# A change to a kernel

A Trainium2 kernel in raw Bass for eight cores. Each change is traced through the code before it is run; then its result is given, and at the end why.

## The inputs

From the reference program:

~~~python
kernel_name = 'mk_sandwich_d2_jaxref_1024_82a218'
~~~

The reference program's inputs, by name, type and shape, before any split over the cores:

~~~text
L0_attn_x: float32 [16, 2048, 1024]
L0_attn_ln1_w: float32 [1024]
L0_attn_ln1_b: float32 [1024]
L0_attn_ln2_w: float32 [1024]
L0_attn_ln2_b: float32 [1024]
L0_attn_time_decay: float32 [1024]
L0_attn_time_first: float32 [1024]
L0_attn_time_mix_k: float32 [1, 1, 1024]
L0_attn_time_mix_v: float32 [1, 1, 1024]
L0_attn_time_mix_r: float32 [1, 1, 1024]
L0_attn_w_key: float32 [1024, 1024]
L0_attn_w_value: float32 [1024, 1024]
L0_attn_w_recept: float32 [1024, 1024]
L0_attn_w_output: float32 [1024, 1024]
L0_attn_f_time_mix_k: float32 [1, 1, 1024]
L0_attn_f_time_mix_r: float32 [1, 1, 1024]
L0_attn_f_w_key: float32 [1024, 4096]
L0_attn_f_w_recept: float32 [1024, 1024]
L0_attn_f_w_value: float32 [4096, 1024]
L0_ffn_W_r: float32 [1024, 1024]
L0_ffn_W_k: float32 [1024, 1024]
L0_ffn_W_v: float32 [1024, 1024]
L0_ffn_mu_r: float32 [1024]
L0_ffn_mu_k: float32 [1024]
L1_attn_w_qkv: float32 [1024, 3072]
L1_attn_w_out: float32 [1024, 1024]
L1_ffn_W_r: float32 [1024, 1024]
L1_ffn_W_k: float32 [1024, 1024]
L1_ffn_W_v: float32 [1024, 1024]
L1_ffn_mu_r: float32 [1024]
L1_ffn_mu_k: float32 [1024]
~~~

## The kernel

This version passes the check below. Parts that the changes do not touch are left out, as marked.

~~~python
import contextlib
import numpy as np
import concourse.bass as bass
import concourse.mybir as mybir
F32 = mybir.dt.float32
BF16 = mybir.dt.bfloat16
AF = mybir.ActivationFunctionType
ALU = mybir.AluOpType
D = 1024
EPS = 1e-5
class Signal:
    def __init__(self, nc, stack, name):
        self.h = stack.enter_context(nc.semaphore(name))
        self.n = 0
        self.b = 0
    def up(self, by=1):
        self.n += by
        return self.h
class Tables:
    def __init__(self):
        self.now = None
    def use(self, a, name):
        if self.now != name:
            a.preload_act_table_set(name)
            self.now = name
class Signals:
    NAMES = (
        "ident",
        "w_ld0", "w_ld1", "w_ld2", "w_ld3", "w_cast", "prm",
        "x_ld0", "x_ld1", "c_ld0", "c_ld1", "r_ld",
        "st0", "st1", "st2", "st3",
        "bn", "var", "std", "lnr", "ybf", "tp", "yt", "aff",
# ... lines 33 to 39 stand in the diff
        self.every = [Signal(nc, stack, n) for n in self.NAMES]
        for n, s in zip(self.NAMES, self.every):
            self.__setattr__(n, s)
    def new_stage(self):
        for s in self.every:
            s.b = s.n
        return [(s.h, s.n) for s in self.every if s.n > 0]
def stage_entry(e, stand):
    for h, n in stand:
        e.wait_ge(h, n)
def ln_vector(v, S, xs, st, ag, ve, nb, k):
    nt = len(xs)
    for i, x in enumerate(xs):
        v.bn_stats(st[:, 12 * i:12 * i + 6], x[:, 0:512]).then_inc(S.bn.up(), 1)
        v.bn_stats(st[:, 12 * i + 6:12 * i + 12], x[:, 512:1024]).then_inc(S.bn.up(), 1)
    v.wait_ge(S.bn.h, S.bn.n)
    for i in range(nt):
        v.bn_aggr(ag[:, 2 * i:2 * i + 2], st[:, 12 * i:12 * i + 12]).then_inc(S.bn.up(), 1)
    v.wait_ge(S.bn.h, S.bn.n)
    v.tensor_scalar(ve, ag[:, 1:2 * nt:2], EPS, None, ALU.add).then_inc(S.var.up(), 1)
    v.wait_ge(S.std.h, S.std.b + k + 1)
    v.reciprocal(ve, ve).then_inc(S.bn.up(), 1)
    v.wait_ge(S.bn.h, S.bn.n)
    v.scalar_tensor_tensor(nb, ag[:, 0:2 * nt:2], -1.0, ve, ALU.mult, ALU.mult).then_inc(S.lnr.up(), 1)
def ln_root(a, S, ve, k):
    S.tables.use(a, "sqrt_and_others")
    a.wait_ge(S.var.h, S.var.b + k + 1)
    a.activation(ve, ve, AF.Sqrt).then_inc(S.std.up(), 1)
    a.wait_ge(S.lnr.h, S.lnr.b + k + 1)
def rows(ap):
    return ap.rearrange("(r p) c -> r p c", p=128)
def stats_rows(v, S, x, st, i):
    v.bn_stats(st[:, 12 * i:12 * i + 6], x[0]).then_inc(S.bn.up(), 1)
    v.bn_stats(st[:, 12 * i + 6:12 * i + 12], x[1]).then_inc(S.bn.up(), 1)
def stats_end(v, S, st, ag, nm, nt):
    v.wait_ge(S.bn.h, S.bn.n)
    for i in range(nt):
        v.bn_aggr(ag[:, 2 * i:2 * i + 2], st[:, 12 * i:12 * i + 12]).then_inc(S.bn.up(), 1)
    v.wait_ge(S.bn.h, S.bn.n)
    v.tensor_scalar(nm, ag[:, 0:2 * nt:2], -1.0, None, ALU.mult).then_inc(S.var.up(), 1)
def stats_vector(v, S, xs, st, ag, nm, k):
    nt = len(xs)
    if k >= 2:
        v.wait_ge(S.std.h, S.std.b + (2 + nt) * (k - 1))
    for i, x in enumerate(xs):
        stats_rows(v, S, x, st, i)
    stats_end(v, S, st, ag, nm, nt)
def stats_scalar(a, S, ag, nm, ve, nb, eps, nt, k):
# ... lines 88 to 91 left out
    a.activation(ve, ve, AF.Exp, scale=-0.5).then_inc(S.std.up(), 1)
# ... lines 93 to 96 left out
def halves(x):
    return (x[:, 0:512], x[:, 512:1024])
MEM0 = 16800
def stage_mixer(nc, block, S, ident, x_in, mT, w_key, w_value, w_recept, prm_d):
    stand = S.new_stage()
    mem = contextlib.ExitStack()
    CH = 256
    NCH = 8
    def sb(name, shape, dt):
        return mem.enter_context(nc.sbuf_tensor("A" + name, shape, dt))
    wts = [sb(n, [128, 8, 1024], BF16) for n in ("wk", "wv", "wr")]
    wk, wv, wr = wts
    prm = sb("prm", [128, 8, 8], F32)
    eu8 = sb("eu8", [128, 8], F32)
    dk8 = sb("dk8", [128, 8], F32)
    yT = sb("yT", [128, 8, 2049], BF16)
    ybf = sb("ybf", [128, 4, 1024], BF16)
    xt = sb("xt", [128, 2, 4, 1024], F32)
    st = sb("st", [128, 2, 48], F32)
    ag = sb("ag", [128, 2, 8], F32)
    ve = sb("ve", [128, 2, 4], F32)
    nb = sb("nb", [128, 2, 4], F32)
    diff = sb("diff", [128, CH], BF16)
    mix = sb("mix", [128, 2, 8, CH], BF16)
# ... lines 121 to 129 left out
    pT = [mem.enter_context(nc.psum_tensor(f"ApT{i}", [128, 8, 128], BF16)) for i in range(2)]
    pM = [mem.enter_context(nc.psum_tensor(f"ApM{i}", [128, 512], F32)) for i in range(4)]
    mem.close()
    x_rows = rows(x_in)
    m_rows = mT.rearrange("(a p) t -> a p t", p=128)
    xld = (S.x_ld0, S.x_ld1)
# ... lines 136 to 369 left out
def stage_wout(nc, block, S, x_in, mT, z_out, w_output):
    stand = S.new_stage()
    mem = contextlib.ExitStack()
    def sb(name, shape, dt):
        return mem.enter_context(nc.sbuf_tensor("F" + name, shape, dt))
    wo = sb("wo", [128, 8, 1024], BF16)
    mTc = sb("mTc", [128, 2, 8, 512], BF16)
    xt = sb("xt", [128, 2, 4, 1024], F32)
    zt = sb("zt", [128, 2, 4, 1024], F32)
    st = sb("st", [128, 2, 48], F32)
    ag = sb("ag", [128, 2, 8], F32)
    ve = sb("ve", [128, 2, 4], F32)
    nb = sb("nb", [128, 2, 4], F32)
    pA = [mem.enter_context(nc.psum_tensor(f"FpA{i}", [128, 512], F32)) for i in range(2)]
    mem.close()
    x_rows, z_rows = rows(x_in), rows(z_out)
    m_rows = mT.rearrange("(a p) t -> p a t", p=128)
    xld = (S.x_ld0, S.x_ld1)
    mld = (S.c_ld0, S.c_ld1)
    zst = (S.st0, S.st1)
    def sync(e):
        stage_entry(e, stand)
        def load(u):
# ... lines 393 to 400 left out
        for u in range(8):
            if u < 7:
                load(u + 1)
            for i in range(4):
                e.wait_ge(S.res.h, S.res.b + u * 8 + 2 * i + 2)
                e.dma_start(out=z_rows[u * 4 + i], in_=zt[:, u % 2, i, :]).then_inc(zst[u % 2].up(16), 16)
        e.wait_ge(zst[0].h, zst[0].n)
        e.wait_ge(zst[1].h, zst[1].n)
    def vector(v):
        stage_entry(v, stand)
        for u in range(8):
            pr = u % 2
            v.wait_ge(xld[pr].h, xld[pr].b + 64 * (u // 2 + 1))
            ln_vector(v, S, [xt[:, pr, i, :] for i in range(4)], st[:, pr], ag[:, pr], ve[:, pr], nb[:, pr], u)
            for g in range(8):
                mt, nh = g // 2, g % 2
                v.wait_ge(S.r_ps.h, S.r_ps.b + u * 8 + g + 1)
                v.wait_ge(S.ybf.h, S.ybf.b + u * 4 + mt + 1)
                zz = zt[:, pr, mt, nh * 512:nh * 512 + 512]
                v.tensor_add(zz, zz, pA[g % 2][:]).then_inc(S.res.up(), 1)
    def scalar(a):
        stage_entry(a, stand)
        for u in range(8):
# ... lines 424 to 427 left out
            for i in range(4):
                a.activation(zt[:, pr, i, :], xt[:, pr, i, :], AF.Identity, bias=nb[:, pr, i:i + 1],
                             scale=ve[:, pr, i:i + 1]).then_inc(S.ybf.up(), 1)
    def gpsimd(g):
        stage_entry(g, stand)
        for j in range(8):
            g.dma_start(out=wo[:, j, :], in_=w_output[j * 128:j * 128 + 128, :]).then_inc(S.p_ld0.up(16), 16)
    def tensor(t):
        stage_entry(t, stand)
        t.wait_ge(S.p_ld0.h, S.p_ld0.b + 8 * 16)
        for u in range(8):
            pr = u % 2
            t.wait_ge(mld[pr].h, mld[pr].b + 16 * (u // 2 + 1))
            for g in range(8):
                mt, nh = g // 2, g % 2
                if u * 8 + g >= 2:
                    t.wait_ge(S.res.h, S.res.b + u * 8 + g - 1)
                for dt in range(8):
                    ins = t.matmul(pA[g % 2][:], mTc[:, pr, dt, mt * 128:mt * 128 + 128],
                                   wo[:, dt, nh * 512:nh * 512 + 512], start=(dt == 0), stop=(dt == 7))
                ins.then_inc(S.r_ps.up(), 1)
    block.sync(sync)
    block.vector(vector)
# ... lines 451 to 719 stand in the diff
    block.scalar(scalar)
    block.gpsimd(gpsimd)
    block.tensor(tensor)
class CmixMem:
    def __init__(self, nc, P, w_at):
        def at(name, off, shape, dt):
            return nc.alloc_sbuf_tensor_at(P + name, shape, dt, offset=MEM0 + off)
        self.w = [at(n, off, [128, 8, 1024], BF16) for n, off in zip(("wr", "wk", "wv"), w_at)]
        self.mixk = at("mixk", 32768, [128, 2, 8, 512], BF16)
        self.mixr = at("mixr", 49152, [128, 8, 512], BF16)
        self.act = at("act", 57344, [128, 8, 512], BF16)
        self.sr = at("sr", 81920, [128, 4, 1024], F32)
        self.outf = at("outf", 98304, [128, 4, 1024], F32)
        self.xt = at("xt", 114688, [128, 4, 1024], F32)
        self.ybf = at("ybf", 180736, [128, 4, 1024], BF16)
        self.yT = at("yT", 188928, [128, 8, 513], BF16)
        self.diff = at("diff", 197152, [128, 2, 512], BF16)
        self.xr = at("xr", 199200, [128, 2, 1024], F32)
        self.st = at("st", 207392, [128, 2, 48], F32)
        self.ag = at("ag", 207776, [128, 2, 8], F32)
        self.nm = at("nm", 207840, [128, 2, 4], F32)
        self.ve = at("ve", 207872, [128, 2, 4], F32)
        self.nb = at("nb", 207904, [128, 2, 4], F32)
        self.mur = at("mur", 207936, [128, 8], F32)
        self.muk = at("muk", 207968, [128, 8], F32)
# ... lines 745 to 754 stand in the diff
    pT = [mem.enter_context(nc.psum_tensor(P + f"pT{i}", [128, 8, 128], BF16)) for i in range(2)]
    pG = [mem.enter_context(nc.psum_tensor(P + f"pG{i}", [128, 512], F32)) for i in range(3)]
    pK = [mem.enter_context(nc.psum_tensor(P + f"pK{i}", [128, 512], F32)) for i in range(3)]
    mem.close()
    wr, wk, wv = M.w
    x_rows, o_rows = rows(x_in), rows(x_out)
    xld = (S.c_ld0, S.c_ld1)
    NS = 8
    norms = ["in0", "in1"]
    for p in range(NS):
        if p + 2 < NS:
            norms.append(f"in{p + 2}")
        norms.append(f"out{p}")
    def sync(e):
        stage_entry(e, stand)
        e.dma_start(out=M.mur[:], in_=mu_d[0]).then_inc(S.prm.up(16), 16)
        e.dma_start(out=M.muk[:], in_=mu_d[1]).then_inc(S.prm.up(16), 16)
        def load(q):
            if q > 0:
                e.wait_ge(S.ybf.h, S.ybf.b + 4 * q)
            for i in range(4):
                e.dma_start(out=M.xt[:, i, :], in_=x_rows[q * 4 + i]).then_inc(S.x_ld0.up(16), 16)
        def again(q, i):
            r = q * 4 + i
            if r >= 2:
                e.wait_ge(S.res.h, S.res.b + r - 1)
            e.dma_start(out=M.xr[:, i % 2, :], in_=x_rows[r]).then_inc(xld[i % 2].up(16), 16)
        def store(q, i):
            e.wait_ge(S.res.h, S.res.b + q * 4 + i + 1)
            e.dma_start(out=o_rows[q * 4 + i], in_=M.outf[:, i, :]).then_inc(S.st0.up(16), 16)
# ... lines 785 to 798 left out
        e.wait_ge(S.st0.h, S.st0.n)
    def vector(v):
        stage_entry(v, stand)
        v.memset(M.zero[:], 0.0).then_inc(S.step.up(), 1)
        v.memset(M.eps[:], EPS).then_inc(S.step.up(), 1)
        def norm_in(q):
            k = norms.index(f"in{q}")
            v.wait_ge(S.x_ld0.h, S.x_ld0.b + 64 * (q + 1))
            stats_vector(v, S, [halves(M.xt[:, i, :]) for i in range(4)], M.st[:, k % 2], M.ag[:, k % 2],
                         M.nm[:, k % 2], k)
        def mixes(q, cb):
# ... lines 810 to 827 left out
        for cb in range(8):
            mixes(0, cb)
        for p in range(NS):
            if p + 2 < NS:
                norm_in(p + 2)
            for dt in range(8):
# ... lines 834 to 836 left out
                ru = M.relu[:, dt % 2, :]
# ... lines 838 to 842 left out
            for g in range(8):
                mt, nh = g // 2, g % 2
# ... lines 845 to 860 left out
        def root(name):
            k = norms.index(name)
            a.wait_ge(S.ybf.h, S.ybf.n)
            a.wait_ge(S.oln.h, S.oln.n)
            ve, nb = M.ve[:, k % 2], M.nb[:, k % 2]
            stats_scalar(a, S, M.ag[:, k % 2], M.nm[:, k % 2], ve, nb, M.eps, 4, k)
            return ve, nb
        def norm_in(q):
            ve, nb = root(f"in{q}")
            if q > 0:
                a.wait_ge(S.tp.h, S.tp.b + 8 * q)
            for i in range(4):
                a.activation(M.ybf[:, i, :], M.xt[:, i, :], AF.Identity, bias=nb[:, i:i + 1],
                             scale=ve[:, i:i + 1]).then_inc(S.ybf.up(), 1)
# ... lines 875 to 910 left out
        ve, nb = root(f"out{NS - 1}")
        for i in range(4):
            out(i, ve, nb)
    def gpsimd(g):
        stage_entry(g, stand)
        prefetch(g)
        for r in range(4 * NS):
            i = r % 4
            g.wait_ge(S.oln.h, S.oln.b + r + 1)
            g.wait_ge(xld[i % 2].h, xld[i % 2].b + 16 * (r // 2 + 1))
            g.tensor_add(M.outf[:, i, :], M.outf[:, i, :], M.xr[:, i % 2, :]).then_inc(S.res.up(), 1)
# ... lines 922 to 984 left out
        def at(name, off, shape, dt):
            return nc.alloc_sbuf_tensor_at("L" + name, shape, dt, offset=MEM0 + off)
# ... lines 987 to 990 left out
        self.xt = at("xt", 98816, [128, 2, 4, 1024], F32)
        self.wqkv = at("wqkv", 131584, [128, 8, 3072], BF16)
# ... lines 993 to 997 left out
        self.yT = at("yT", 180736, [128, 2, 8, 512], BF16)
        self.wout = at("wout", 180736, [128, 8, 1024], BF16)
        self.ybf = at("ybf", 197120, [128, 4, 1024], BF16)
        self.oL = at("oL", 197120, [128, 2, 1024], BF16)
        self.dsb = at("dsb", 201216, [128, 2, 512], F32)
        self.st = at("st", 205312, [128, 2, 48], F32)
        self.ag = at("ag", 205696, [128, 2, 8], F32)
        self.ve = at("ve", 205760, [128, 2, 4], F32)
        self.nb = at("nb", 205792, [128, 2, 4], F32)
        self.nm = at("nm", 205824, [128, 2, 4], F32)
        self.eps = at("eps", 205856, [128, 1], F32)
# ... lines 1009 to 1011 left out
def load_wqkv(g, S, M, wqkv_d):
    for part, sig in ((1024, S.p_ld0), (0, S.p_ld1), (2048, S.p_ld2)):
        for a in range(8):
            g.dma_start(out=M.wqkv[:, a, part:part + 1024],
                        in_=wqkv_d[a * 128:a * 128 + 128, part:part + 1024]).then_inc(sig.up(16), 16)
def stage_qkv(nc, block, S, ident, s, M, x_in):
    stand = S.new_stage()
    mem = contextlib.ExitStack()
    N = f"L{s}"
    pT = [mem.enter_context(nc.psum_tensor(N + f"pT{i}", [128, 8, 128], BF16)) for i in range(2)]
    pQ = [mem.enter_context(nc.psum_tensor(N + f"pQ{i}", [128, 512], F32)) for i in range(6)]
    mem.close()
    x_rows = x_in.rearrange("(s i g) d -> s g i d", s=2, g=4)
    xld = (S.x_ld0, S.x_ld1)
    wld = (S.p_ld0, S.p_ld1, S.p_ld2)
    xt, ybf, yT = M.xt, M.ybf, M.yT
    st, ag, nm, ve, nb = M.st, M.ag, M.nm, M.ve, M.nb
    def sync(e):
        stage_entry(e, stand)
        for g in range(4):
            if g >= 2:
                e.wait_ge(S.ybf.h, S.ybf.b + 4 * (g - 1))
            for i in range(4):
                e.dma_start(out=xt[:, g % 2, i, :],
                            in_=x_rows[s, g, i * 128:i * 128 + 128, :]).then_inc(xld[g % 2].up(16), 16)
# ... lines 1037 to 1070 left out
        def turned(g):
            for cb in range(8):
                a.wait_ge(S.tp.h, S.tp.b + g * 8 + cb + 1)
                a.copy(yT[:, g % 2, cb, :],
                       pT[cb % 2][:, 0:4, :].rearrange("p a q -> p (a q)")).then_inc(S.yt.up(), 1)
# ... lines 1076 to 1135 left out
def stage_attn(nc, block, S, ident, s, M, x_in, x_out, wout_d, prefetch):
    stand = S.new_stage()
    mem = contextlib.ExitStack()
    N = f"L{s}D"
    psc = [mem.enter_context(nc.psum_tensor(N + f"psc{i}", [128, 2, 512], F32)) for i in range(2)]
    poR = [mem.enter_context(nc.psum_tensor(N + f"poR{i}", [128, 512], F32)) for i in range(2)]
    poD = [mem.enter_context(nc.psum_tensor(N + f"poD{i}", [128, 512], F32)) for i in range(2)]
# ... lines 1143 to 1145 left out
    x_rows = x_in.rearrange("(s i g) d -> s g i d", s=2, g=4)
    o_rows = x_out.rearrange("(s i g) d -> s g i d", s=2, g=4)
# ... lines 1148 to 1151 left out
    xld = (S.x_ld0, S.x_ld1, S.c_ld0, S.c_ld1)
    ost = (S.o_st0, S.o_st1, S.o_st2, S.o_st3)
# ... lines 1154 to 1198 left out
        def turned(p):
            it, hp = pairs[p]
            for kind in range(2):
                v.wait_ge(S.ot.h, S.ot.b + 2 * p + kind + 1)
                to = M.odg[:, it % 2, kind, :, hp * 130:hp * 130 + 130].rearrange("p i (b c) -> p b i c", c=65)
                v.tensor_copy(to, poB[kind][:, 0:528].rearrange("p (b i c) -> p b i c", b=2, c=66)[:, :, :, 0:65]
                              ).then_inc(S.og.up(), 1)
# ... lines 1206 to 1215 left out
        for p, (it, hp) in enumerate(pairs):
# ... lines 1217 to 1242 left out
        for it in range(4):
# ... lines 1244 to 1267 left out
        for it in range(4):
# ... lines 1269 to 1286 left out
        for it in range(4):
# ... lines 1288 to 1297 left out
    def tensor(t):
# ... lines 1299 to 1330 left out
        def values(n):
# ... lines 1332 to 1334 left out
            po = poD if j < 4 else poR
# ... lines 1336 to 1349 left out
        def turn(p):
# ... lines 1351 to 1375 left out
        def turn4(it):
            for cb in range(8):
# ... lines 1378 to 1382 left out
                else:
                    t.wait_ge(S.yt.h, S.yt.b + q // 8 * 4 + q % 8 - 4 + 1)
                for ib in range(4):
                    t.wait_ge(S.o3.h, S.o3.b + (it * 4 + ib) * 2 + 2)
                    ins = t.transpose(poB[cb % 2][:, ib * 128:ib * 128 + 128],
                                      M.osum[:, it * 4 + ib, cb * 128:cb * 128 + 128], ident[:])
                ins.then_inc(S.tp.up(), 1)
        turn4(0)
        t.wait_ge(S.p_ld3.h, S.p_ld3.n)
        for it in range(4):
            t.wait_ge(S.aff.h, S.aff.b + it * 4 + 4)
            t.wait_ge(S.yt.h, S.yt.b + it * 4 + 4)
            for mt in range(4):
# ... lines 1396 to 1398 left out
                if r >= 3:
                    t.wait_ge(S.oln.h, S.oln.b + 2 * (r - 2))
# ... lines 1401 to 1404 left out
                ins.then_inc(S.r_ps.up(), 1)
# ... lines 1406 to 1411 left out
def _ap(nc, n, sh, dt=F32, kind="ExternalInput"):
    return nc.dram_tensor(n, sh, dt, kind=kind).ap()
def build_fused():
    nc = bass.Bass("TRN2", target_bir_lowering=False)
    x_in = _ap(nc, "x_in", [4096, 1024])
# ... lines 1417 to 1419 left out
    p1p = [_ap(nc, n, [128, 8]) for n in ("ln1w", "ln1b", "tmk", "tmv", "tmr", "td", "tf")]
    wo = _ap(nc, "wo", [1024, 1024])
    fwk = _ap(nc, "fwk", [1024, 4096])
    frc = _ap(nc, "frc", [1024, 1024])
    fwv = _ap(nc, "fwv", [4096, 1024])
    p2p = [_ap(nc, n, [128, 8]) for n in ("ln2w", "ln2b", "ftmk", "ftmr")]
    g_w = [_ap(nc, n, [1024, 1024]) for n in ("g_wrT", "g_wkT", "g_wvT")]
    g_mu = [_ap(nc, n, [128, 8]) for n in ("g_mur", "g_muk")]
    h_w = [_ap(nc, n, [1024, 1024]) for n in ("h_wrT", "h_wkT", "h_wvT")]
    h_mu = [_ap(nc, n, [128, 8]) for n in ("h_mur", "h_muk")]
    wqkv = _ap(nc, "wqkv", [1024, 3072])
    wout = _ap(nc, "wout", [1024, 1024])
# ... lines 1432 to 1438 stand in the diff
    x3 = _ap(nc, "x3", [4096, 1024], F32, kind="Internal")
    stack = contextlib.ExitStack()
    S = Signals(nc, stack)
    ident = stack.enter_context(nc.sbuf_tensor("ident", [128, 128], BF16))
    with nc.Block() as block:
        @block.gpsimd
        def _(g):
            g.memset(ident[:], 0.0).then_inc(S.ident.up(), 1)
            g.wait_ge(S.ident.h, 1)
            g.affine_select(out=ident[:], in_=ident[:], compare_op=ALU.not_equal, fill=1.0, base=0,
# ... lines 1449 to 1463 stand in the diff
                       (lambda g: load_cmix(g, S, H, h_w)) if s else (lambda g: load_wqkv(g, S, M, wqkv)))
        stage_cmix(nc, block, S, ident, "H", H, x3, out, h_w, h_mu, lambda g: None)
    stack.close()
    return nc
def _pack8(v):
    return np.ascontiguousarray(np.asarray(v, np.float32).reshape(8, 128).T)
def _cc(a):
    return np.ascontiguousarray(np.asarray(a, np.float32))
def kernel(**inp):
    NCORES = 8
    x = np.asarray(inp["L0_attn_x"], np.float32)
# ... lines 1475 to 1506 left out
    res = run_bass_kernel_spmd(
# ... lines 1508 to 1512 left out
~~~

## The check

Each version is built for the chip and then run in the instruction-level simulator with its race detector on. The run must end, and the outputs must be finite and agree with the reference within bounds. A version can fail by a data race, a semaphore race, a deadlock, NaN or inf, wrong values, a read of memory that it has not written, or a refusal by the build. The simulator fills memory that was never written with NaN and refuses most reads of bytes that still belong to an earlier tile.

## Change 1, to the kernel above

~~~diff
--- before.py
+++ after.py
@@ -33,7 +33,8 @@
         "dif", "mix", "k_ps", "k_ev", "v_ps", "v_ev", "r_ps", "r_ev",
         "rl", "act", "omul", "oln", "res", "step",
         "scan", "den", "rden", "mt",
-        "vt", "vaug", "vdil", "p_ld0", "p_ld1", "p_ld2", "p_ld3", "p_ld4", "p_ld5", "p_ld6", "p_ld7", "o_st0", "o_st1", "o_st2", "o_st3", "po_d", "sc", "pt", "po", "ob", "ot", "og", "scl", "ol", "o3",
+        "vt", "vaug", "vdil", "p_ld0", "p_ld1", "p_ld2", "p_ld3", "p_ld4", "p_ld5", "p_ld6", "p_ld7", "p_ld8", "p_ld9", "p_ld10", "p_ld11", "p_ld12", "p_ld13",
+        "z_ld0", "z_ld1", "a_ld0", "a_ld1", "o_st0", "o_st1", "o_st2", "o_st3", "po_d", "sc", "pt", "po", "ob", "ot", "og", "scl", "ol", "o3",
     )
     def __init__(self, nc, stack):
         self.tables = Tables()
@@ -451,269 +452,338 @@
     block.scalar(scalar)
     block.gpsimd(gpsimd)
     block.tensor(tensor)
-def stage_fkey(nc, block, S, ident, z_in, actT, srf, fwk_d, frc_d, prm_d):
+class FfnMem:
+    def __init__(self, nc):
+        def at(name, off, shape, dt):
+            return nc.alloc_sbuf_tensor_at("F" + name, shape, dt, offset=MEM0 + off)
+        self.fk = at("fk", 0, [128, 8, 4096], BF16)
+        self.fr = at("fr", 65536, [128, 8, 1024], BF16)
+        self.fv = at("fv", 81920, [128, 32, 1024], BF16)
+        self.actb = at("actb", 139264, [128, 3, 4, 512], BF16)
+        self.xt = at("xt", 151552, [128, 4, 1024], F32)
+        self.yT = at("yT", 167936, [128, 8, 513], BF16)
+        self.mixk = at("mixk", 176160, [128, 8, 512], BF16)
+        self.ybf = at("ybf", 184352, [128, 4, 1024], BF16)
+        self.diff = at("diff", 192544, [128, 2, 512], BF16)
+        self.mixr = at("mixr", 194592, [128, 8, 512], BF16)
+        self.srfb = at("srfb", 202784, [128, 2, 1024], BF16)
+        self.st = at("st", 206880, [128, 2, 48], F32)
+        self.ag = at("ag", 207264, [128, 2, 8], F32)
+        self.nm = at("nm", 207328, [128, 2, 4], F32)
+        self.ve = at("ve", 207360, [128, 2, 4], F32)
+        self.nb = at("nb", 207392, [128, 2, 4], F32)
+        self.prm = at("prm", 207424, [128, 4, 8], F32)
+        self.zero = at("zero", 207552, [128, 8], BF16)
+        self.eps = at("eps", 207584, [128, 1], F32)
+        self.relu = at("relu", 207616, [128, 2, 512], F32)
+        self.actc = at("actc", 0, [128, 2, 8, 2048], BF16)
+        self.zc = at("zc", 151552, [128, 2, 4, 1024], F32)
+        self.xr = at("xr", 184352, [128, 2, 1024], F32)
+        self.gate = at("gate", 192544, [128, 2, 512], F32)
+        self.srfc = at("srfc", 196640, [128, 4, 1024], BF16)
+def load_ffn(g, S, M, fk_d, fr_d, fv_d):
+    for c, sig in enumerate((S.p_ld7, S.p_ld8, S.p_ld9, S.p_ld10)):
+        for a in range(8):
+            g.dma_start(out=M.fk[:, a, c * 1024:c * 1024 + 1024],
+                        in_=fk_d[a * 128:a * 128 + 128, c * 1024:c * 1024 + 1024]).then_inc(sig.up(16), 16)
+    for a in range(8):
+        g.dma_start(out=M.fr[:, a, :], in_=fr_d[a * 128:a * 128 + 128, :]).then_inc(S.p_ld11.up(16), 16)
+    for a in range(28):
+        g.dma_start(out=M.fv[:, a, :], in_=fv_d[a * 128:a * 128 + 128, :]).then_inc(S.p_ld12.up(16), 16)
+def stage_ffn(nc, block, S, ident, M, x_in, z_in, x_out, act_d, srf_d, fk_d, fr_d, fv_d, prm_d, next_wv, next_rest):
     stand = S.new_stage()
     mem = contextlib.ExitStack()
-    def sb(name, shape, dt):
-        return mem.enter_context(nc.sbuf_tensor("F" + name, shape, dt))
-    fwk = sb("fwk", [128, 8, 4096], BF16)
-    frc = sb("frc", [128, 8, 1024], BF16)
-    prm = sb("prm", [128, 4, 8], F32)
-    yT = sb("yT", [128, 8, 2049], BF16)
-    ybf = sb("ybf", [128, 4, 1024], BF16)
-    xt = sb("xt2", [128, 2, 4, 1024], F32)
-    st = sb("st2", [128, 2, 48], F32)
-    ag = sb("ag2", [128, 2, 8], F32)
-    ve = sb("ve2", [128, 2, 4], F32)
-    nb = sb("nb2", [128, 2, 4], F32)
-    diff = sb("diff", [128, 512], BF16)
-    mix = sb("mix", [128, 8, 512], BF16)
-    actb = sb("actb", [128, 2, 512], BF16)
-    srfb = sb("srfb", [128, 4, 1024], BF16)
-    relu = sb("relu", [128, 512], F32)
     pT = [mem.enter_context(nc.psum_tensor(f"FpT{i}", [128, 8, 128], BF16)) for i in range(2)]
-    pB = [mem.enter_context(nc.psum_tensor(f"FpB{i}", [128, 512], F32)) for i in range(2)]
+    pK = [mem.enter_context(nc.psum_tensor(f"FpK{i}", [128, 512], F32)) for i in range(4)]
+    pR = [mem.enter_context(nc.psum_tensor(f"FpR{i}", [128, 512], F32)) for i in range(2)]
     mem.close()
-    z_rows, srf_rows = rows(z_in), rows(srf)
-    a_rows = actT.rearrange("(a p) t -> a p t", p=128)
-    xld = (S.x_ld0, S.x_ld1)
-    ast = (S.st0, S.st1)
-    def wblock(j):
-        if j < 32:
-            return fwk[:, j // 4, (j % 4) * 1024:(j % 4) * 1024 + 1024]
-        return frc[:, j - 32, :]
+    z_rows, x_rows, o_rows = rows(z_in), rows(x_in), rows(x_out)
+    s_rows = srf_d.rearrange("(u r p) c -> u p r c", r=4, p=128)
+    a_blk = act_d.rearrange("(u g p) t -> u g p t", g=8, p=128)
+    ast = (S.st0, S.st1, S.st2)
+    xld = (S.c_ld0, S.c_ld1)
+    zld = (S.z_ld0, S.z_ld1)
+    ald = (S.a_ld0, S.a_ld1)
+    ost = (S.o_st0, S.o_st1)
+    gst = (S.o_st2, S.o_st3)
+    NS = 8
+    TURN = 24
+    def act_out(n):
+        return [(ast[s].h, ast[s].b + 16 * ((n - s + 2) // 3)) for s in range(3) if n > s]
     def sync(e):
         stage_entry(e, stand)
+        def load(q):
+            if q > 0:
+                e.wait_ge(S.ybf.h, S.ybf.b + 4 * q)
+            for i in range(4):
+                e.dma_start(out=M.xt[:, i, :], in_=z_rows[q * 4 + i]).then_inc(S.x_ld0.up(16), 16)
+        def put(n):
+            e.wait_ge(S.act.h, S.act.b + 4 * n + 4)
+            e.dma_start(out=a_blk[n // 8, n % 8], in_=M.actb[:, n % 3].rearrange("p a t -> p (a t)")
+                        ).then_inc(ast[n % 3].up(16), 16)
+        load(0)
         for j, p in enumerate(prm_d):
-            e.dma_start(out=prm[:, j, :], in_=p).then_inc(S.prm.up(16), 16)
-        for s in range(2):
-            for slab in range(4):
-                q = s * 4 + slab
-                if q >= 2:
-                    e.wait_ge(S.ybf.h, S.ybf.b + (q - 1) * 4)
-                for i in range(4):
-                    e.dma_start(out=xt[:, slab % 2, i, :],
-                                in_=z_rows[s * 16 + slab * 4 + i]).then_inc(xld[slab % 2].up(16), 16)
-            for ch in range(4):
-                c = s * 4 + ch
-                for ft in range(32):
-                    e.wait_ge(S.act.h, S.act.b + c * 32 + ft + 1)
-                    e.dma_start(out=a_rows[ft][:, c * 512:c * 512 + 512],
-                                in_=actb[:, ft % 2, :]).then_inc(ast[ft % 2].up(16), 16)
-                for i in range(4):
-                    e.wait_ge(S.r_ev.h, S.r_ev.b + c * 8 + 2 * i + 2)
-                    e.dma_start(out=srf_rows[c * 4 + i], in_=srfb[:, i, :]).then_inc(S.st2.up(16), 16)
-        e.wait_ge(ast[0].h, ast[0].n)
-        e.wait_ge(ast[1].h, ast[1].n)
-        e.wait_ge(S.st2.h, S.st2.n)
-    def vector(v):
-        stage_entry(v, stand)
-        v.wait_ge(S.prm.h, S.prm.b + 64)
-        def mixes(off, j):
-            for cb in range(8):
-                v.wait_ge(S.mix.h, S.mix.n)
-                v.tensor_sub(diff[:], yT[:, cb, 1 + off:513 + off], yT[:, cb, off:512 + off]).then_inc(S.dif.up(), 1)
-                v.wait_ge(S.dif.h, S.dif.n)
-                v.scalar_tensor_tensor(mix[:, cb, :], diff[:], prm[:, j, cb:cb + 1], yT[:, cb, off:512 + off],
-                                       ALU.mult, ALU.add).then_inc(S.mix.up(), 1)
-        for s in range(2):
-            v.wait_ge(S.mix.h, S.mix.n)
-            v.memset(yT[:, :, 0:1], 0.0).then_inc(S.dif.up(), 1)
-            for slab in range(4):
-                pr = slab % 2
-                q = s * 4 + slab
-                v.wait_ge(xld[pr].h, xld[pr].b + 64 * (q // 2 + 1))
-                ln_vector(v, S, [xt[:, pr, i, :] for i in range(4)], st[:, pr], ag[:, pr], ve[:, pr], nb[:, pr], q)
-            v.wait_ge(S.yt.h, S.yt.b + (s * 4 + 4) * 8)
-            for cb in range(8):
-                v.tensor_scalar(yT[:, cb, 1:2049], yT[:, cb, 1:2049], prm[:, 0, cb:cb + 1], prm[:, 1, cb:cb + 1],
-                                ALU.mult, ALU.add).then_inc(S.aff.up(), 1)
-            v.wait_ge(S.aff.h, S.aff.n)
-            v.wait_ge(S.dif.h, S.dif.n)
-            for ch in range(4):
-                c = s * 4 + ch
-                if c > 0:
-                    v.wait_ge(S.r_ps.h, S.r_ps.b + c * 8)
-                mixes(ch * 512, 2)
-                for ft in range(32):
-                    i = c * 32 + ft
-                    v.wait_ge(S.k_ps.h, S.k_ps.b + i + 1)
-                    v.wait_ge(S.act.h, S.act.n)
-                    v.tensor_scalar_max(relu[:], pB[ft % 2][:], 0.0).then_inc(S.rl.up(), 1)
-                    if i >= 2:
-                        v.wait_ge(ast[ft % 2].h, ast[ft % 2].b + 16 * (i // 2))
-                    v.wait_ge(S.rl.h, S.rl.n)
-                    v.tensor_mul(actb[:, ft % 2, :], relu[:], relu[:]).then_inc(S.act.up(), 1)
-                mixes(ch * 512, 3)
-    def scalar(a):
-        stage_entry(a, stand)
-        for s in range(2):
-            for slab in range(4):
-                pr = slab % 2
-                q = s * 4 + slab
-                ln_root(a, S, ve[:, pr], q)
-                if q > 0:
-                    a.wait_ge(S.tp.h, S.tp.b + q * 8)
-                for i in range(4):
-                    a.activation(ybf[:, i, :], xt[:, pr, i, :], AF.Identity, bias=nb[:, pr, i:i + 1],
-                                 scale=ve[:, pr, i:i + 1]).then_inc(S.ybf.up(), 1)
-                if slab == 0 and s > 0:
-                    a.wait_ge(S.mix.h, S.mix.b + s * 64)
-                for cb in range(8):
-                    a.wait_ge(S.tp.h, S.tp.b + q * 8 + cb + 1)
-                    a.copy(yT[:, cb, 1 + slab * 512:513 + slab * 512],
-                           pT[cb % 2][:, 0:4, :].rearrange("p a q -> p (a q)")).then_inc(S.yt.up(), 1)
-            for ch in range(4):
-                c = s * 4 + ch
-                if c > 0:
-                    a.wait_ge(S.st2.h, S.st2.b + 64 * c)
-                for g in range(8):
-                    mt, nh = g // 2, g % 2
-                    a.wait_ge(S.r_ps.h, S.r_ps.b + c * 8 + g + 1)
-                    S.tables.use(a, "sigmoid_and_others")
-                    a.activation(srfb[:, mt, nh * 512:nh * 512 + 512], pB[g % 2][:],
-                                 AF.Sigmoid).then_inc(S.r_ev.up(), 1)
-    def gpsimd(g):
-        stage_entry(g, stand)
-        for j in range(40):
-            src = (fwk_d[j // 4 * 128:j // 4 * 128 + 128, (j % 4) * 1024:(j % 4) * 1024 + 1024] if j < 32
-                   else frc_d[(j - 32) * 128:(j - 32) * 128 + 128, :])
-            g.dma_start(out=wblock(j), in_=src).then_inc(S.p_ld0.up(16), 16)
-    def tensor(t):
-        stage_entry(t, stand)
-        t.wait_ge(S.p_ld0.h, S.p_ld0.b + 40 * 16)
-        for s in range(2):
-            for slab in range(4):
-                q = s * 4 + slab
-                for cb in range(8):
-                    if q * 8 + cb >= 2:
-                        t.wait_ge(S.yt.h, S.yt.b + q * 8 + cb - 1)
-                    for i in range(4):
-                        if cb == 0:
-                            t.wait_ge(S.ybf.h, S.ybf.b + q * 4 + i + 1)
-                        ins = t.transpose(pT[cb % 2][:, i, :], ybf[:, i, cb * 128:cb * 128 + 128], ident[:])
-                    ins.then_inc(S.tp.up(), 1)
-            for ch in range(4):
-                c = s * 4 + ch
-                for ft in range(32):
-                    if ft >= 2:
-                        t.wait_ge(S.rl.h, S.rl.b + c * 32 + ft - 1)
-                    elif c > 0:
-                        t.wait_ge(S.r_ev.h, S.r_ev.b + c * 8 - 1 + ft)
-                    for ct in range(8):
-                        if ft == 0:
-                            t.wait_ge(S.mix.h, S.mix.b + c * 16 + ct + 1)
-                        ins = t.matmul(pB[ft % 2][:], fwk[:, ct, ft * 128:ft * 128 + 128], mix[:, ct, :],
-                                       start=(ct == 0), stop=(ct == 7))
-                    ins.then_inc(S.k_ps.up(), 1)
-                for g in range(8):
-                    mt, nh = g // 2, g % 2
-                    if g >= 2:
-                        t.wait_ge(S.r_ev.h, S.r_ev.b + c * 8 + g - 1)
-                    else:
-                        t.wait_ge(S.rl.h, S.rl.b + c * 32 + 31 + g)
-                    for ct in range(8):
-                        if g == 0:
-                            t.wait_ge(S.mix.h, S.mix.b + c * 16 + 8 + ct + 1)
-                        ins = t.matmul(pB[g % 2][:], mix[:, ct, mt * 128:mt * 128 + 128],
-                                       frc[:, ct, nh * 512:nh * 512 + 512], start=(ct == 0), stop=(ct == 7))
-                    ins.then_inc(S.r_ps.up(), 1)
-    block.sync(sync)
-    block.vector(vector)
-    block.scalar(scalar)
-    block.gpsimd(gpsimd)
-    block.tensor(tensor)
-def stage_fvalue(nc, block, S, x_in, z_in, actT, srf, x_out, fwv_d):
-    stand = S.new_stage()
-    mem = contextlib.ExitStack()
-    def sb(name, shape, dt):
-        return mem.enter_context(nc.sbuf_tensor("F" + name, shape, dt))
-    fwv = sb("fwv", [128, 32, 1024], BF16)
-    actc = sb("actc", [128, 2, 32, 512], BF16)
-    zc = sb("zc", [128, 2, 4, 1024], F32)
-    srfc = sb("srfc", [128, 2, 4, 1024], BF16)
-    xc = sb("xc", [128, 4, 1024], F32)
-    gate = sb("gate", [128, 512], F32)
-    st = sb("st3", [128, 2, 48], F32)
-    ag = sb("ag3", [128, 2, 8], F32)
-    ve = sb("ve3", [128, 2, 4], F32)
-    nb = sb("nb3", [128, 2, 4], F32)
-    pC = [mem.enter_context(nc.psum_tensor(f"FpC{i}", [128, 512], F32)) for i in range(2)]
-    mem.close()
-    x_rows, z_rows, srf_rows, o_rows = rows(x_in), rows(z_in), rows(srf), rows(x_out)
-    a_cols = actT.rearrange("(a p) t -> p a t", p=128)
-    ald = (S.c_ld0, S.c_ld1)
-    zld = (S.x_ld0, S.x_ld1)
-    ost = (S.st0, S.st1)
-    def sync(e):
-        stage_entry(e, stand)
-        def load(u):
-            pr = u % 2
-            if u >= 2:
-                e.wait_ge(S.v_ps.h, S.v_ps.b + (u - 1) * 8)
-                e.wait_ge(ost[pr].h, ost[pr].n)
-            e.dma_start(out=actc[:, pr], in_=a_cols[:, :, u * 512:u * 512 + 512]).then_inc(ald[pr].up(16), 16)
+            e.dma_start(out=M.prm[:, j, :], in_=p).then_inc(S.prm.up(16), 16)
+        load(1)
+        for q in range(NS):
+            for n in range(6):
+                put(q * 8 + n)
+            if q + 2 < NS:
+                load(q + 2)
+            put(q * 8 + 6)
+            put(q * 8 + 7)
             for i in range(4):
-                e.dma_start(out=zc[:, pr, i, :], in_=z_rows[u * 4 + i]).then_inc(zld[pr].up(16), 16)
-                e.dma_start(out=srfc[:, pr, i, :], in_=srf_rows[u * 4 + i]).then_inc(zld[pr].up(16), 16)
-        load(0)
-        for u in range(8):
-            if u < 7:
-                load(u + 1)
-            if u > 0:
-                e.wait_ge(S.res.h, S.res.b + u * 4)
+                e.wait_ge(S.r_ev.h, S.r_ev.b + q * 8 + 2 * i + 2)
+                e.dma_start(out=s_rows[q, :, i, :], in_=M.srfb[:, i % 2, :]).then_inc(gst[i % 2].up(16), 16)
+        def acts(u):
+            if u < 2:
+                e.wait_ge(S.k_ps.h, S.k_ps.b + 256)
+            else:
+                e.wait_ge(S.v_ps.h, S.v_ps.b + 8 * (u - 1))
+            for h, n in act_out(8 * (u + 1)):
+                e.wait_ge(h, n)
+            e.dma_start(out=M.actc[:, u % 2], in_=a_blk[u].rearrange("g p t -> p g t")).then_inc(ald[u % 2].up(16), 16)
+        def zload(u):
+            if u == 0:
+                e.wait_ge(S.ybf.h, S.ybf.b + 4 * NS)
+            elif u == 1:
+                e.wait_ge(S.mix.h, S.mix.b + 16 * NS)
+                e.wait_ge(S.k_ps.h, S.k_ps.b + 256)
+            else:
+                e.wait_ge(ost[u % 2].h, ost[u % 2].n)
             for i in range(4):
-                e.dma_start(out=xc[:, i, :], in_=x_rows[u * 4 + i]).then_inc(S.r_ld.up(16), 16)
-            for i in range(4):
-                e.wait_ge(S.res.h, S.res.b + u * 4 + i + 1)
-                e.dma_start(out=o_rows[u * 4 + i], in_=zc[:, u % 2, i, :]).then_inc(ost[u % 2].up(16), 16)
+                e.dma_start(out=M.zc[:, u % 2, i, :], in_=z_rows[u * 4 + i]).then_inc(zld[u % 2].up(16), 16)
+        def gates(u):
+            if u == 0:
+                e.wait_ge(S.r_ps.h, S.r_ps.b + 8 * NS)
+                e.wait_ge(gst[0].h, gst[0].n)
+                e.wait_ge(gst[1].h, gst[1].n)
+            else:
+                e.wait_ge(S.v_ev.h, S.v_ev.b + 8 * u)
+            e.dma_start(out=M.srfc[:], in_=s_rows[u]).then_inc(S.r_ld.up(16), 16)
+        def again(u, i):
+            r = u * 4 + i
+            if r >= 2:
+                e.wait_ge(S.res.h, S.res.b + r - 1)
+            e.dma_start(out=M.xr[:, i % 2, :], in_=x_rows[r]).then_inc(xld[i % 2].up(16), 16)
+        def store(u, i):
+            e.wait_ge(S.res.h, S.res.b + u * 4 + i + 1)
+            e.dma_start(out=o_rows[u * 4 + i], in_=M.zc[:, u % 2, i, :]).then_inc(ost[u % 2].up(16), 16)
+        zload(0)
+        acts(0)
+        gates(0)
+        zload(1)
+        acts(1)
+        for u in range(NS):
+            if u + 2 < NS:
+                acts(u + 2)
+            if u + 1 < NS:
+                gates(u + 1)
+            again(u, 0)
+            again(u, 1)
+            store(u, 0)
+            again(u, 2)
+            store(u, 1)
+            again(u, 3)
+            store(u, 2)
+            store(u, 3)
+            if u + 2 < NS:
+                zload(u + 2)
         e.wait_ge(ost[0].h, ost[0].n)
         e.wait_ge(ost[1].h, ost[1].n)
     def vector(v):
         stage_entry(v, stand)
-        for u in range(8):
+        v.memset(M.zero[:], 0.0).then_inc(S.step.up(), 1)
+        v.memset(M.eps[:], EPS).then_inc(S.step.up(), 1)
+        def norm_in(q):
+            v.wait_ge(S.x_ld0.h, S.x_ld0.b + 64 * (q + 1))
+            stats_vector(v, S, [halves(M.xt[:, i, :]) for i in range(4)], M.st[:, q % 2], M.ag[:, q % 2],
+                         M.nm[:, q % 2], q)
+        def mixes(to, j, q, cb):
+            v.wait_ge(S.yt.h, S.yt.b + 9 * q + cb + 2)
+            i = S.mix.n - S.mix.b
+            if i >= 2:
+                v.wait_ge(S.mix.h, S.mix.b + i - 1)
+            d = M.diff[:, i % 2, :]
+            v.tensor_sub(d, M.yT[:, cb, 1:513], M.yT[:, cb, 0:512]).then_inc(S.dif.up(), 1)
+            v.wait_ge(S.dif.h, S.dif.n)
+            v.scalar_tensor_tensor(to[:, cb, :], d, M.prm[:, j, cb:cb + 1], M.yT[:, cb, 0:512],
+                                   ALU.mult, ALU.add).then_inc(S.mix.up(), 1)
+        norm_in(0)
+        v.wait_ge(S.prm.h, S.prm.b + 64)
+        for cb in range(8):
+            mixes(M.mixk, 2, 0, cb)
+        for q in range(NS):
+            for ft in range(32):
+                n = q * 32 + ft
+                g = n // 4
+                v.wait_ge(S.rl.h, S.rl.b + n + 1)
+                if ft % 4 == 0 and g >= 3:
+                    v.wait_ge(ast[g % 3].h, ast[g % 3].b + 16 * (g // 3))
+                ru = M.relu[:, n % 2, :]
+                v.tensor_mul(M.actb[:, g % 3, ft % 4, :], ru, ru).then_inc(S.act.up(), 1)
+                if ft < 8:
+                    if ft == 0 and q > 0:
+                        v.wait_ge(S.r_ps.h, S.r_ps.b + 8 * q)
+                    mixes(M.mixr, 3, q, ft)
+                if ft == 9 and q + 1 < NS:
+                    norm_in(q + 1)
+            if q + 1 < NS:
+                v.wait_ge(S.k_ps.h, S.k_ps.b + 32 * (q + 1))
+                for cb in range(8):
+                    mixes(M.mixk, 2, q + 1, cb)
+        for u in range(NS):
             pr = u % 2
-            v.wait_ge(zld[pr].h, zld[pr].b + 128 * (u // 2 + 1))
+            k = NS + u
+            v.wait_ge(zld[pr].h, zld[pr].b + 64 * (u // 2 + 1))
+            v.wait_ge(S.r_ld.h, S.r_ld.b + 16 * (u + 1))
+            v.wait_ge(S.std.h, S.std.b + 6 * (k - 1))
             for g in range(8):
                 mt, nh = g // 2, g % 2
-                v.wait_ge(S.v_ps.h, S.v_ps.b + u * 8 + g + 1)
-                v.wait_ge(S.omul.h, S.omul.n)
-                v.tensor_mul(gate[:], srfc[:, pr, mt, nh * 512:nh * 512 + 512], pC[g % 2][:]).then_inc(S.v_ev.up(), 1)
+                n = u * 8 + g
+                v.wait_ge(S.v_ps.h, S.v_ps.b + n + 1)
+                if n >= 2:
+                    v.wait_ge(S.omul.h, S.omul.b + n - 1)
+                v.tensor_mul(M.gate[:, g % 2, :], M.srfc[:, mt, nh * 512:nh * 512 + 512],
+                             pK[n % 4][:]).then_inc(S.v_ev.up(), 1)
                 v.wait_ge(S.v_ev.h, S.v_ev.n)
-                zz = zc[:, pr, mt, nh * 512:nh * 512 + 512]
-                v.tensor_add(zz, zz, gate[:]).then_inc(S.omul.up(), 1)
-            v.wait_ge(S.omul.h, S.omul.n)
-            ln_vector(v, S, [zc[:, pr, i, :] for i in range(4)], st[:, pr], ag[:, pr], ve[:, pr], nb[:, pr], u)
-            v.wait_ge(S.r_ld.h, S.r_ld.b + 64 * (u + 1))
-            for i in range(4):
-                v.wait_ge(S.oln.h, S.oln.b + u * 4 + i + 1)
-                v.tensor_add(zc[:, pr, i, :], zc[:, pr, i, :], xc[:, i, :]).then_inc(S.res.up(), 1)
+                zz = M.zc[:, pr, mt, nh * 512:nh * 512 + 512]
+                v.tensor_add(zz, zz, M.gate[:, g % 2, :]).then_inc(S.omul.up(), 1)
+                if nh == 1:
+                    v.wait_ge(S.omul.h, S.omul.n)
+                    stats_rows(v, S, halves(M.zc[:, pr, mt, :]), M.st[:, k % 2], mt)
+            stats_end(v, S, M.st[:, k % 2], M.ag[:, k % 2], M.nm[:, k % 2], 4)
     def scalar(a):
         stage_entry(a, stand)
-        for u in range(8):
-            pr = u % 2
-            ln_root(a, S, ve[:, pr], u)
+        a.wait_ge(S.step.h, S.step.b + 2)
+        def root(k):
+            a.wait_ge(S.ybf.h, S.ybf.n)
+            a.wait_ge(S.oln.h, S.oln.n)
+            ve, nb = M.ve[:, k % 2], M.nb[:, k % 2]
+            stats_scalar(a, S, M.ag[:, k % 2], M.nm[:, k % 2], ve, nb, M.eps, 4, k)
+            return ve, nb
+        def norm_in(q, i, ve, nb):
+            a.activation(M.ybf[:, i, :], M.xt[:, i, :], AF.Identity, bias=nb[:, i:i + 1],
+                         scale=ve[:, i:i + 1]).then_inc(S.ybf.up(), 1)
+        def turned(q):
+            if q > 0:
+                a.wait_ge(S.mix.h, S.mix.b + 16 * q)
+            a.wait_ge(S.yt.h, S.yt.n)
+            a.copy(M.yT[:, :, 0:1], M.zero[:].unsqueeze(2) if q % 4 == 0 else M.yT[:, :, 512:513]).then_inc(S.yt.up(), 1)
+            a.wait_ge(S.yt.h, S.yt.n)
+            for cb in range(8):
+                a.wait_ge(S.tp.h, S.tp.b + q * 8 + cb + 1)
+                a.activation(M.yT[:, cb, 1:513], pT[cb % 2][:, 0:4, :].rearrange("p a q -> p (a q)"), AF.Identity,
+                             bias=M.prm[:, 1, cb:cb + 1], scale=M.prm[:, 0, cb:cb + 1]).then_inc(S.yt.up(), 1)
+        ve, nb = root(0)
+        for i in range(4):
+            norm_in(0, i, ve, nb)
+        a.wait_ge(S.prm.h, S.prm.b + 64)
+        turned(0)
+        for q in range(NS):
+            for ft in range(32):
+                n = q * 32 + ft
+                a.wait_ge(S.k_ps.h, S.k_ps.b + n + 1)
+                if n >= 2:
+                    a.wait_ge(S.act.h, S.act.b + n - 1)
+                a.activation(M.relu[:, n % 2, :], pK[n % 4][:], AF.Relu).then_inc(S.rl.up(), 1)
+                if q + 1 < NS:
+                    if ft == 15:
+                        ve, nb = root(q + 1)
+                        a.wait_ge(S.tp.h, S.tp.b + 8 * (q + 1))
+                    if 16 <= ft < 20:
+                        norm_in(q + 1, ft - 16, ve, nb)
+                    if ft == TURN:
+                        turned(q + 1)
+            S.tables.use(a, "sigmoid_and_others")
+            for g in range(8):
+                mt, nh = g // 2, g % 2
+                n = q * 8 + g
+                a.wait_ge(S.r_ps.h, S.r_ps.b + n + 1)
+                if nh == 0 and n >= 4:
+                    a.wait_ge(gst[mt % 2].h, gst[mt % 2].b + 16 * (n // 4))
+                a.activation(M.srfb[:, mt % 2, nh * 512:nh * 512 + 512], pR[n % 2][:], AF.Sigmoid).then_inc(S.r_ev.up(), 1)
+        for u in range(NS):
+            ve, nb = root(NS + u)
             for i in range(4):
-                a.activation(zc[:, pr, i, :], zc[:, pr, i, :], AF.Identity, bias=nb[:, pr, i:i + 1],
-                             scale=ve[:, pr, i:i + 1]).then_inc(S.oln.up(), 1)
+                a.activation(M.zc[:, u % 2, i, :], M.zc[:, u % 2, i, :], AF.Identity, bias=nb[:, i:i + 1],
+                             scale=ve[:, i:i + 1]).then_inc(S.oln.up(), 1)
     def gpsimd(g):
         stage_entry(g, stand)
-        for j in range(32):
-            g.dma_start(out=fwv[:, j, :], in_=fwv_d[j * 128:j * 128 + 128, :]).then_inc(S.p_ld0.up(16), 16)
+        load_ffn(g, S, M, fk_d, fr_d, fv_d)
+        for h, n in act_out(64):
+            g.wait_ge(h, n)
+        for a in range(28, 32):
+            g.dma_start(out=M.fv[:, a, :], in_=fv_d[a * 128:a * 128 + 128, :]).then_inc(S.p_ld13.up(16), 16)
+        g.wait_ge(S.r_ps.h, S.r_ps.b + 8 * NS)
+        next_wv(g)
+        for u in range(NS):
+            if u == 6:
+                g.wait_ge(S.v_ps.h, S.v_ps.b + 8 * 7)
+                next_rest(g)
+            for i in range(4):
+                r = u * 4 + i
+                g.wait_ge(S.oln.h, S.oln.b + r + 1)
+                g.wait_ge(xld[i % 2].h, xld[i % 2].b + 16 * (r // 2 + 1))
+                g.tensor_add(M.zc[:, u % 2, i, :], M.zc[:, u % 2, i, :], M.xr[:, i % 2, :]).then_inc(S.res.up(), 1)
     def tensor(t):
         stage_entry(t, stand)
-        for u in range(8):
+        wld = (S.p_ld7, S.p_ld8, S.p_ld9, S.p_ld10)
+        def turn(q):
+            for cb in range(8):
+                if q * 8 + cb >= 2:
+                    n = q * 8 + cb - 2
+                    t.wait_ge(S.yt.h, S.yt.b + 9 * (n // 8) + n % 8 + 2)
+                for i in range(4):
+                    if cb == 0:
+                        t.wait_ge(S.ybf.h, S.ybf.b + q * 4 + i + 1)
+                    ins = t.transpose(pT[cb % 2][:, i, :], M.ybf[:, i, cb * 128:cb * 128 + 128], ident[:])
+                ins.then_inc(S.tp.up(), 1)
+        turn(0)
+        for q in range(NS):
+            for ft in range(32):
+                n = q * 32 + ft
+                if q == 0 and ft % 8 == 0:
+                    t.wait_ge(wld[ft // 8].h, wld[ft // 8].n)
+                if n >= 4:
+                    t.wait_ge(S.rl.h, S.rl.b + n - 3)
+                for ct in range(8):
+                    if ft == 0:
+                        t.wait_ge(S.mix.h, S.mix.b + q * 16 + ct + 1)
+                    ins = t.matmul(pK[n % 4][:], M.fk[:, ct, ft * 128:ft * 128 + 128], M.mixk[:, ct, :],
+                                   start=(ct == 0), stop=(ct == 7))
+                ins.then_inc(S.k_ps.up(), 1)
+                if ft == TURN and q + 1 < NS:
+                    turn(q + 1)
+            if q == 0:
+                t.wait_ge(S.p_ld11.h, S.p_ld11.n)
+            for g in range(8):
+                mt, nh = g // 2, g % 2
+                n = q * 8 + g
+                if n >= 2:
+                    t.wait_ge(S.r_ev.h, S.r_ev.b + n - 1)
+                for ct in range(8):
+                    if g == 0:
+                        t.wait_ge(S.mix.h, S.mix.b + q * 16 + 8 + ct + 1)
+                    ins = t.matmul(pR[n % 2][:], M.mixr[:, ct, mt * 128:mt * 128 + 128],
+                                   M.fr[:, ct, nh * 512:nh * 512 + 512], start=(ct == 0), stop=(ct == 7))
+                ins.then_inc(S.r_ps.up(), 1)
+        t.wait_ge(S.rl.h, S.rl.b + 256)
+        t.wait_ge(S.p_ld12.h, S.p_ld12.n)
+        for u in range(NS):
             pr = u % 2
             t.wait_ge(ald[pr].h, ald[pr].b + 16 * (u // 2 + 1))
-            if u == 0:
-                t.wait_ge(S.p_ld0.h, S.p_ld0.b + 32 * 16)
             for g in range(8):
                 mt, nh = g // 2, g % 2
-                if u * 8 + g >= 2:
-                    t.wait_ge(S.v_ev.h, S.v_ev.b + u * 8 + g - 1)
+                n = u * 8 + g
+                if n >= 4:
+                    t.wait_ge(S.v_ev.h, S.v_ev.b + n - 3)
                 for ft in range(32):
-                    ins = t.matmul(pC[g % 2][:], actc[:, pr, ft, mt * 128:mt * 128 + 128],
-                                   fwv[:, ft, nh * 512:nh * 512 + 512], start=(ft == 0), stop=(ft == 31))
+                    if n == 0 and ft == 28:
+                        t.wait_ge(S.p_ld13.h, S.p_ld13.n)
+                    at = ft % 4 * 512 + mt * 128
+                    ins = t.matmul(pK[n % 4][:], M.actc[:, pr, ft // 4, at:at + 128],
+                                   M.fv[:, ft, nh * 512:nh * 512 + 512], start=(ft == 0), stop=(ft == 31))
                 ins.then_inc(S.v_ps.up(), 1)
     block.sync(sync)
     block.vector(vector)
@@ -745,10 +815,12 @@
         self.zero = at("zero", 208000, [128, 8], BF16)
         self.eps = at("eps", 208032, [128, 1], F32)
         self.relu = at("relu", 208064, [128, 2, 512], F32)
+def load_one(g, w, d, sig):
+    for a in range(8):
+        g.dma_start(out=w[:, a, :], in_=d[a * 128:a * 128 + 128, :]).then_inc(sig.up(16), 16)
 def load_cmix(g, S, M, w_d):
     for w, d, sig in zip(M.w, w_d, (S.p_ld4, S.p_ld5, S.p_ld6)):
-        for a in range(8):
-            g.dma_start(out=w[:, a, :], in_=d[a * 128:a * 128 + 128, :]).then_inc(sig.up(16), 16)
+        load_one(g, w, d, sig)
 def stage_cmix(nc, block, S, ident, P, M, x_in, x_out, w_d, mu_d, prefetch):
     stand = S.new_stage()
     mem = contextlib.ExitStack()
@@ -1432,7 +1504,7 @@
     out = _ap(nc, "out", [4096, 1024], F32, kind="ExternalOutput")
     mT = _ap(nc, "mT", [1024, 4096], BF16, kind="Internal")
     z_scr = _ap(nc, "z_scr", [4096, 1024], F32, kind="Internal")
-    actT = _ap(nc, "actT", [4096, 4096], BF16, kind="Internal")
+    actT = _ap(nc, "actT", [8192, 2048], BF16, kind="Internal")
     srf = _ap(nc, "srf", [4096, 1024], BF16, kind="Internal")
     x1 = _ap(nc, "x1", [4096, 1024], F32, kind="Internal")
     x2 = _ap(nc, "x2", [4096, 1024], F32, kind="Internal")
@@ -1449,15 +1521,14 @@
                             pattern=[[-1, 128]], channel_multiplier=1).then_inc(S.ident.up(), 1)
         stage_mixer(nc, block, S, ident, x_in, mT, wk, wv, wr, p1p)
         stage_wout(nc, block, S, x_in, mT, z_scr, wo)
-        stage_fkey(nc, block, S, ident, z_scr, actT, srf, fwk, frc, p2p)
-        stage_fvalue(nc, block, S, x_in, z_scr, actT, srf, x1, fwv)
+        F = FfnMem(nc)
         G = CmixMem(nc, "G", (0, 16384, 65536))
         H = CmixMem(nc, "H", (131584, 147968, 164352))
         M = AttnMem(nc)
-        def ahead_g(g):
-            load_cmix(g, S, G, g_w)
-            load_wqkv(g, S, M, wqkv)
-        stage_cmix(nc, block, S, ident, "G", G, x1, x2, g_w, g_mu, ahead_g)
+        stage_ffn(nc, block, S, ident, F, x_in, z_scr, x1, actT, srf, fwk, frc, fwv, p2p,
+                  lambda g: load_one(g, G.w[2], g_w[2], S.p_ld6),
+                  lambda g: (load_one(g, G.w[0], g_w[0], S.p_ld4), load_one(g, G.w[1], g_w[1], S.p_ld5)))
+        stage_cmix(nc, block, S, ident, "G", G, x1, x2, g_w, g_mu, lambda g: load_wqkv(g, S, M, wqkv))
         for s in range(2):
             stage_qkv(nc, block, S, ident, s, M, x2)
             stage_attn(nc, block, S, ident, s, M, x2, x3, wout,
~~~

### Trace

1. The hunks, in diff order.
 - Signals: adds p_ld8 to p_ld13, z_ld0/1 and a_ld0/1.
 - stage_fkey and stage_fvalue become FfnMem (fixed offsets), load_ffn and one stage_ffn. PSUM is pT×2, pK×4 and pR×2, one bank each, 8 in all.
 - load_one is split out of load_cmix.
 - actT becomes [8192, 2048].
 - build_fused loads G.w during stage_ffn, and G's prefetch shrinks to load_wqkv.

2. Offsets in FfnMem.
 - fk 0–65536, fr –81920, fv –147456, actb 139264–151552, xt –167936.
 - yT 167936–176144, mixk 176160–184352, ybf –192544, diff –194592, mixr –202784, srfb –206880.
 - The small tensors end at 207588, and relu is 207616–211712.
 - With MEM0 the end is 228512 bytes, and 224 KiB is 229376. CmixMem's relu already ends higher, at 212160 + 16800.
 - Deliberate overlays: fv rows 28–31 on actb, actc on fk, zc[0] on xt, zc[1] on yT+mixk, xr on ybf, gate on diff and the head of mixr, srfc on the rest of mixr and srfb[0].

3. Does each overlay wait for the old reader?
 - fv 28–31: gpsimd waits `act_out(64)`. The slot counts (64-s+2)//3 are 22, 21 and 21, which sum to 64.
 - actc: acts(0) and acts(1) wait k_ps 256 = 8·32.
 - zc[0]: ybf 32, so every norm of xt is done.
 - zc[1]: mix 128 and k_ps 256. Mixes number 8·(8+8) = 128.
 - srfc: r_ps 64 and both gst totals.
 - xr: again(0,0) follows acts(2), which waits v_ps 8, on a PE that finishes in program order after turn(7).
 - gate: vector waits r_ld, which lies behind r_ps 64, and that lies behind mix 128, so diff and mixr are free.

4. Normalisation pipeline.
 - load(q) waits ybf 4q before overwriting xt.
 - norm_in(q+1) runs on vector at ft 9. Scalar takes its root at ft 15, waits tp 8(q+1) before overwriting ybf, and writes ybf at ft 16–19.
 - Each stats call is worth 6 std counts by `(2 + nt) * (k - 1)`. The tail's `6 * (k - 1)` at k=8 asks 42, that is roots 0–6. The lines producing those counts are left out, but stats_vector rests on the same number.
 - ve and nb reuse is held by root's ybf.n and oln.n waits.

5. yT. turned(q) gives 9 yt counts, the edge column and then 8.
 - mixes waits 9q+cb+2: q=0, cb=0 asks 2 and q=7, cb=7 asks 72, both exact.
 - turned(q) waits mix 16q. Vector has mixk(0..q-1) and mixr(0..q-1) there, 16q in all.
 - The edge copy reads column 512 after its own yt wait, and `a.wait_ge(S.yt.h, S.yt.n)` stands before column 512 is rewritten.
 - Zero enters at q = 0 and 4, matching the old two-sequence split.
 - turn waits the yt of its index minus 2, with the same factor 9.

6. Is there a cycle at TURN=24? Tensor issues matmul 24, then turn(q+1), which needs ybf.
 - Scalar writes ybf after Relus 16–19, needing k_ps only through 20, and root needs vector's ft 9.
 - Scalar after Relu 24 needs tp, which tensor supplies. pT's release needs yt from that same turned call, cb by cb. It moves.
 - Sync: load(q+2) waits ybf 4(q+2), reached at scalar ft 19, after put 5 has needed act 24. Puts 6 and 7 follow. No cycle.
 - Sigmoid at mt=2 needs the store of mt=0, which sync reaches after put 7. Act 31 does not depend on sigmoid. It drains.

7. Slots and banks.
 - pK: matmul n waits rl n-3, so n-4 is evacuated. The tail restarts pK[0] behind rl 256 and then uses v_ev n-3.
 - pR waits r_ev n-1.
 - relu: Relu n waits act n-1.
 - actb: group 3 waits ast[0] 16, group 63 waits ast[0] 16·21, both exact.
 - Can a shared DMA semaphore be met by a later DMA? put(n+3) needs vector's wait for put(n), so each ast has one in flight. gst, r_ld and x_ld0 likewise follow their consumers.

8. Tail.
 - acts(u≥2) waits v_ps 8(u-1); for u=2 that is 8, slot 0 free.
 - gates(u+1) waits v_ev 8(u+1).
 - zload(u+2) waits every prior store of its slot.
 - Vector u needs gates(u), issued in iteration u-1, and zload(u), issued in u-2. Neither waits on u.
 - xld asks 16(r//2+1), the last 256; again waits res r-1.
 - stats_rows waits omul.n after each row pair.
 - Gpsimd's add follows oln, and the store follows res.

9. Layout and legality.
 - act_d row (u·8+g)·128+p holds [4, 512], read back at `ft % 4 * 512 + mt * 128` in group ft//4. It matches the put.
 - srf is written and read through the same s_rows view.
 - Gate's tensor_mul has one PSUM input, within the limit the Trainium skill gives for VectorE. Gpsimd touches only SBUF. Each matmul output is 512 fp32, one bank.

10. Prefetch of G.
 - w[2] at 65536–81920 covers fr and follows r_ps 64.
 - w[0] and w[1] cover 0–32768, actc[0], whose last reader is u=6. The gpsimd waits v_ps 56, exactly after u=6; actc[1] is untouched.
 - Their counts enter G's stand list, so G begins with them landed. Whether G's matmul waits use n or b is left out. H already has its weights loaded in an earlier stage.

11. Names. "F"+"xt", "st", "ag", "ve" and "nb" now occur both in stage_wout and in FfnMem, whereas the removed code used xt2, st2 and so on. Could that be refused? No printed line rejects repeated names for closed allocations, and the Trainium skill does not say. It stays an open risk.

12. Weighing. No race, cycle, wrong index or unwritten read follows from the printed lines. The riskiest new access is fv rows 28–31 landing on actb, closed by `for h, n in act_out(64): g.wait_ge(h, n)`. The repeated tensor names are the main residual doubt. The forecast is a pass.

Verdict before the run: it passes the check (chance of passing: 73 in 100).

### Result

The version passed the check. It also gave the right result on a Trainium2 chip.

## Why change 1 passed

A near version failed with a semaphore race:

~~~text
SemaphoreRace: Activation (I-14887) waits for semaphore $115 st3 >= 16, which can be met by SP (I-12360) (incremented it to 16) and also by SP (I-12362) (incremented it to 32): on hardware the wait may pass after either.
~~~

From that version to this one:

~~~diff
--- before.py
+++ after.py
@@ -506,4 +506,5 @@
     ald = (S.a_ld0, S.a_ld1)
     ost = (S.o_st0, S.o_st1)
+    gst = (S.o_st2, S.o_st3)
     NS = 8
     TURN = 24
@@ -534,5 +535,5 @@
             for i in range(4):
                 e.wait_ge(S.r_ev.h, S.r_ev.b + q * 8 + 2 * i + 2)
-                e.dma_start(out=s_rows[q, :, i, :], in_=M.srfb[:, i % 2, :]).then_inc(S.st3.up(16), 16)
+                e.dma_start(out=s_rows[q, :, i, :], in_=M.srfb[:, i % 2, :]).then_inc(gst[i % 2].up(16), 16)
         def acts(u):
             if u < 2:
@@ -556,5 +557,6 @@
             if u == 0:
                 e.wait_ge(S.r_ps.h, S.r_ps.b + 8 * NS)
-                e.wait_ge(S.st3.h, S.st3.n)
+                e.wait_ge(gst[0].h, gst[0].n)
+                e.wait_ge(gst[1].h, gst[1].n)
             else:
                 e.wait_ge(S.v_ev.h, S.v_ev.b + 8 * u)
@@ -700,5 +702,5 @@
                 a.wait_ge(S.r_ps.h, S.r_ps.b + n + 1)
                 if nh == 0 and n >= 4:
-                    a.wait_ge(S.st3.h, S.st3.b + 16 * (n // 2 - 1))
+                    a.wait_ge(gst[mt % 2].h, gst[mt % 2].b + 16 * (n // 4))
                 a.activation(M.srfb[:, mt % 2, nh * 512:nh * 512 + 512], pR[n % 2][:], AF.Sigmoid).then_inc(S.r_ev.up(), 1)
         for u in range(NS):
~~~

The near version broke at the two-slot reuse of `srfb`. Scalar at `mt` = 2 overwrites the slot that SP's store of `mt` = 0 reads, and the store of `mt` = 1 may be in flight too, since its condition, `r_ev` + 4, needs only the Sigmoids before that point.

In the near version both stores raise `st3`, and `16 * (n // 2 - 1)` at n = 4 asks 16. The message says that count can come from I-12360 or from I-12362; these are the stores of `mt` = 0 and `mt` = 1 at q = 0, because the only Scalar wait on `st3` that the repair changes asks for at least 16, and asks exactly 16 only at n = 4 with `st3.b` = 0, so 16 and 32 are the counts after the stage's first two stores. Had the second landed first, Sigmoid would overwrite `srfb[0]` while it was still being read.

The passing version splits the count by slot: `gst[i % 2]` at the store, `gst[mt % 2]` with `16 * (n // 4)` at the wait. At n = 4 that is `gst[0]` at 16, after one slot-0 store. At n = 62 it is `gst[1]` at 240, after 15. The next store on a slot waits for an `r_ev` that Scalar gives only after this wait, so each semaphore has one store in flight. `gates(0)` waits for both totals.

The message shows the ambiguous count, and the Trainium skill's DMA page gives the rule: use one semaphore per in-flight slot.

The trace in hindsight. The forecast was right. Step 7 decided it: it asked "Can a shared DMA semaphore be met by a later DMA?" and closed `gst` with "likewise follow their consumers". That is true, but `16 * (n // 4)` was never run with numbers, and step 12 named `act_out(64)` as the riskiest access instead.

Step 4 rested on the mostly left-out body of `stats_scalar` for six counts per root. Step 10 left open how G's matmul waits count its early weight loads, and step 11 whether repeated "F" names are refused. The pass shows that none of the three breaks this program.

To carry over. Where DMA stores from a two-slot buffer can both be in flight and the wait before reuse counts only one of them, check that it counts a semaphore only that slot's stores raise, and that its multiple equals the earlier stores of that slot.
